# Earlier conditioning projection, finer hand-offs in the attention preparation, and one projection schedule for all GRU groups

A Trainium2 kernel in raw Bass, reviewed for correctness before it was run.

## The reference

~~~python
import numpy as np
import jax
import jax.numpy as jnp
def _softmax(x, axis=-1):
    return jax.nn.softmax(x, axis=axis)
def _gelu(x):
    return jax.nn.gelu(x, approximate=True)
def _silu(x):
    return jax.nn.silu(x)
def _sigmoid(x):
    return jax.nn.sigmoid(x)
def _layernorm(x, axis=-1, eps=1e-05):
    m = jnp.mean(x, axis=axis, keepdims=True)
    v = jnp.var(x, axis=axis, keepdims=True)
    return (x - m) / jnp.sqrt(v + eps)
def _scatter_add(tgt, idx, src, axis=0):
    return tgt.at[idx].add(src)
def _segment_sum(src, seg, n):
    return jax.ops.segment_sum(src, seg, n)
kernel_name = 'mk_cond_resid_d2_seqx_r4_c43050'
def setup_inputs(seed: int=0):
    np.random.seed(seed)
    _w = jnp.asarray
    def _rec_inputs():
        import jax
        import jax.numpy as jnp
        _rk = jax.random.key(seed)
        x = -0.000125 + 0.9999 * jax.random.normal(jax.random.fold_in(_rk, 1), (64, 64, 256), jnp.float32)
        _lenS = 64 - jax.random.randint(jax.random.fold_in(_rk, 7), (64,), 0, max(1, 64 // 4) + 1, jnp.int32)
        _lenS2 = 64 - jax.random.randint(jax.random.fold_in(_rk, 8), (64,), 0, max(1, 64 // 4) + 1, jnp.int32)
        cond_1024 = 0.00782532 + 1.00527 * jax.random.normal(jax.random.fold_in(_rk, 11), (64, 256), jnp.float32)
        return (x, cond_1024)
    x, cond_1024 = _rec_inputs()
    def _L0_cond_setup():
        import jax, jax.numpy as jnp
        import numpy as np
        B, S, D = (8, 1024, 256)
        H = 16
        HD = D // H
        ACT_DIM = 256
        key = jax.random.key(seed)
        ks = jax.random.split(key, 10)
        s = 0.02
        return {'hidden_states': jax.random.normal(ks[0], (B, S, D), jnp.float32), 'activation': jax.random.normal(ks[1], (B, ACT_DIM), jnp.float32), 'W_q': jax.random.normal(ks[2], (D, D), jnp.float32) * s, 'b_q': jnp.zeros((D,), jnp.float32), 'W_kv': jax.random.normal(ks[3], (ACT_DIM, 2 * D), jnp.float32) * s, 'b_kv': jnp.zeros((2 * D,), jnp.float32), 'no_op_k': jax.random.normal(ks[4], (1, H, 1, HD), jnp.float32) * s, 'no_op_v': jax.random.normal(ks[5], (1, H, 1, HD), jnp.float32) * s, 'W_proj': jax.random.normal(ks[6], (D, D), jnp.float32) * s, 'b_proj': jnp.zeros((D,), jnp.float32)}
    _L0_cond_all = _L0_cond_setup()
    _L0_cond_in = {k: v for k, v in _L0_cond_all.items() if k in ('W_q', 'b_q', 'W_kv', 'b_kv', 'no_op_k', 'no_op_v', 'W_proj', 'b_proj')}
    del _L0_cond_all
    def _L1_cond_setup():
        import jax, jax.numpy as jnp
        import numpy as np
        B, T, D_IN, V_IN, E = (64, 128, 256, 256, 256)
        key = jax.random.key(seed)
        ks = jax.random.split(key, 16)
        s = 0.01
        return {'video': jax.random.normal(ks[0], (B, V_IN), jnp.float32), 'seq': jax.random.normal(ks[1], (B, T, D_IN), jnp.float32), 'W_z': jax.random.normal(ks[2], (D_IN, E), jnp.float32) * s, 'U_z': jax.random.normal(ks[3], (E, E), jnp.float32) * s, 'C_z': jax.random.normal(ks[4], (V_IN, E), jnp.float32) * s, 'b_z': jnp.zeros((E,), jnp.float32), 'W_r': jax.random.normal(ks[5], (D_IN, E), jnp.float32) * s, 'U_r': jax.random.normal(ks[6], (E, E), jnp.float32) * s, 'C_r': jax.random.normal(ks[7], (V_IN, E), jnp.float32) * s, 'b_r': jnp.zeros((E,), jnp.float32), 'W': jax.random.normal(ks[8], (D_IN, E), jnp.float32) * s, 'U': jax.random.normal(ks[9], (E, E), jnp.float32) * s, 'C': jax.random.normal(ks[10], (V_IN, E), jnp.float32) * s, 'b': jnp.zeros((E,), jnp.float32)}
    _L1_cond_all = _L1_cond_setup()
    _L1_cond_in = {k: v for k, v in _L1_cond_all.items() if k in ('W_z', 'U_z', 'C_z', 'b_z', 'W_r', 'U_r', 'C_r', 'b_r', 'W', 'U', 'C', 'b')}
    del _L1_cond_all
    return {'x': x, 'cond_1024': cond_1024, 'L0_cond_W_q': _L0_cond_in['W_q'], 'L0_cond_b_q': _L0_cond_in['b_q'], 'L0_cond_W_kv': _L0_cond_in['W_kv'], 'L0_cond_b_kv': _L0_cond_in['b_kv'], 'L0_cond_no_op_k': _L0_cond_in['no_op_k'], 'L0_cond_no_op_v': _L0_cond_in['no_op_v'], 'L0_cond_W_proj': _L0_cond_in['W_proj'], 'L0_cond_b_proj': _L0_cond_in['b_proj'], 'L1_cond_W_z': _L1_cond_in['W_z'], 'L1_cond_U_z': _L1_cond_in['U_z'], 'L1_cond_C_z': _L1_cond_in['C_z'], 'L1_cond_b_z': _L1_cond_in['b_z'], 'L1_cond_W_r': _L1_cond_in['W_r'], 'L1_cond_U_r': _L1_cond_in['U_r'], 'L1_cond_C_r': _L1_cond_in['C_r'], 'L1_cond_b_r': _L1_cond_in['b_r'], 'L1_cond_W': _L1_cond_in['W'], 'L1_cond_U': _L1_cond_in['U'], 'L1_cond_C': _L1_cond_in['C'], 'L1_cond_b': _L1_cond_in['b']}
def reference(x, cond_1024, L0_cond_W_q, L0_cond_b_q, L0_cond_W_kv, L0_cond_b_kv, L0_cond_no_op_k, L0_cond_no_op_v, L0_cond_W_proj, L0_cond_b_proj, L1_cond_W_z, L1_cond_U_z, L1_cond_C_z, L1_cond_b_z, L1_cond_W_r, L1_cond_U_r, L1_cond_C_r, L1_cond_b_r, L1_cond_W, L1_cond_U, L1_cond_C, L1_cond_b):
    import jax
    import jax.numpy as jnp
    def _L0_cond_ref(hidden_states, activation, W_q, b_q, W_kv, b_kv, no_op_k, no_op_v, W_proj, b_proj):
        import jax, jax.numpy as jnp
        import numpy as np
        B, S, D = (8, 1024, 256)
        H = 16
        HD = D // H
        ACT_DIM = 256
        b = hidden_states.shape[0]
        q = hidden_states @ W_q + b_q
        q = q.reshape(b, -1, H, HD).transpose(0, 2, 1, 3)
        kv = activation @ W_kv + b_kv
        k1, v1 = (kv[:, :D], kv[:, D:])
        k1 = k1.reshape(b, 1, H, HD).transpose(0, 2, 1, 3)
        v1 = v1.reshape(b, 1, H, HD).transpose(0, 2, 1, 3)
        k = jnp.concatenate([jnp.broadcast_to(no_op_k, (b, H, 1, HD)), k1], axis=2)
        v = jnp.concatenate([jnp.broadcast_to(no_op_v, (b, H, 1, HD)), v1], axis=2)
        scores = jnp.einsum('bhsd,bhkd->bhsk', q, k)
        w = jax.nn.softmax(scores, axis=-1)
        attn = jnp.einsum('bhsk,bhkd->bhsd', w, v)
        attn = attn.transpose(0, 2, 1, 3).reshape(b, -1, D)
        out = attn @ W_proj + b_proj
        return out
    def _L1_cond_ref(video, seq, W_z, U_z, C_z, b_z, W_r, U_r, C_r, b_r, W, U, C, b):
        import jax, jax.numpy as jnp
        import numpy as np
        B, T, D_IN, V_IN, E = (64, 128, 256, 256, 256)
        vz = video @ C_z + b_z
        vr = video @ C_r + b_r
        vh = video @ C + b
        xz = jnp.einsum('btd,de->bte', seq, W_z)
        xr = jnp.einsum('btd,de->bte', seq, W_r)
        xh = jnp.einsum('btd,de->bte', seq, W)
        def step(h, xs):
            xzt, xrt, xht = xs
            z = jax.nn.sigmoid(xzt + h @ U_z + vz)
            r = jax.nn.sigmoid(xrt + h @ U_r + vr)
            hh = jnp.tanh(xht + r * h @ U + vh)
            h_new = (1.0 - z) * h + z * hh
            return (h_new, h_new)
        h0 = jnp.zeros((seq.shape[0], U.shape[0]), seq.dtype)
        xs = (jnp.swapaxes(xz, 0, 1), jnp.swapaxes(xr, 0, 1), jnp.swapaxes(xh, 0, 1))
        _, out_t = jax.lax.scan(step, h0, xs)
        return jnp.swapaxes(out_t, 0, 1)
    x = x + _L0_cond_ref(x, cond_1024, L0_cond_W_q, L0_cond_b_q, L0_cond_W_kv, L0_cond_b_kv, L0_cond_no_op_k, L0_cond_no_op_v, L0_cond_W_proj, L0_cond_b_proj)
    x = x + _L1_cond_ref(cond_1024, x, L1_cond_W_z, L1_cond_U_z, L1_cond_C_z, L1_cond_b_z, L1_cond_W_r, L1_cond_U_r, L1_cond_C_r, L1_cond_b_r, L1_cond_W, L1_cond_U, L1_cond_C, L1_cond_b)
    return x
_drawn_inputs = setup_inputs
def setup_inputs(seed=0):
    import zlib
    import numpy as np
    out = dict(_drawn_inputs(seed))
    spreads = {'L0_cond_b_q': (0.0, 0.8),
     'L0_cond_b_kv': (0.0, 0.464),
     'L0_cond_b_proj': (0.0, 0.1),
     'L1_cond_b_z': (0.0, 2.0),
     'L1_cond_b_r': (0.0, 2.0),
     'L1_cond_b': (0.0, 0.1)}
    factors = {'L0_cond_W_q': 5.168,
     'L0_cond_no_op_k': 8.0,
     'L0_cond_no_op_v': 8.0,
     'L1_cond_W_z': 7.153,
     'L1_cond_U_z': 44.773,
     'L1_cond_C_z': 8.0,
     'L1_cond_W_r': 24.194,
     'L1_cond_U_r': 64.0,
     'L1_cond_C_r': 8.0,
     'L1_cond_U': 4.192}
    for name, (base, spread) in spreads.items():
        noise = np.random.default_rng([zlib.crc32(name.encode()), seed]).standard_normal(out[name].shape)
        drawn = base * np.exp(spread * noise) if base else spread * noise
        out[name] = jnp.asarray(drawn.astype(out[name].dtype))
    for name, factor in factors.items():
        out[name] = (out[name] * factor).astype(out[name].dtype)
    return out
~~~

## The kernel before

This version passed the check below.

~~~python
from contextlib import ExitStack
import concourse.bass as bass
from concourse import mybir
F32 = mybir.dt.float32
F32R = mybir.dt.float32r
F16 = mybir.dt.float16
I32 = mybir.dt.int32
BF16 = mybir.dt.bfloat16
ALU = mybir.AluOpType
ACT = mybir.ActivationFunctionType
P = 128
HEADS = 16
HALF = 8
GB = 8
TS = 16
GS = 4
BQ, NK, NV, BKV, BP, BZ, BR, BC = 0, 2, 4, 6, 10, 12, 14, 16
VECTORS = 18
H_SCALE = 2.0 ** 10
U_TOP = 2.0 ** 14
WARM_UP = 10
Z, R, C = 0, 1, 2
def build(nc, x, condT_vectors, consts, W_qT, W_kv, W_proj, W_z, U_z, C_z, W_r, U_r, C_r, W, U, C_, out):
    B, T, D = x.shape
    KC = D // P
    G = B // GB
    SLICES = T // TS
    PAIRS = TS // 2
    HD = D // HEADS
    assert B == 64 and KC == 2 and HD * HALF == P and GB * HEADS == P and G == 8
    with ExitStack() as ctx:
        def sb(name, shape, dt=F32):
            return ctx.enter_context(nc.sbuf_tensor(name, shape, dt))
        def sem(name):
            return ctx.enter_context(nc.semaphore(name))
        ps = ctx.enter_context(nc.psum_tensor("ps", [P, 8, 512], F32))
        cst = sb("cst", [P, P + HALF + GB])
        ident = cst[:, 0:P]
        head_mask = cst[:, P:P + HALF]
        batch_mask = cst[:, P + HALF:]
        small = sb("small", [P, KC * B + VECTORS])
        condT = small[:, 0:KC * B].rearrange("p (k b) -> p k b", k=KC)
        bias = small[:, KC * B:]
        wqT = sb("wqT", [P, 2, D])
        wkv = sb("wkv", [P, KC, 2 * D])
        wp = sb("wp", [P, KC, D])
        w_in = [sb(f"w_in{g}", [P, KC, D]) for g in range(3)]
        w_rec = [sb(f"w_rec{g}", [P, KC, D]) for g in range(3)]
        w_hi = [sb(f"w_hi{g}", [P, KC, D], F32R) for g in range(3)]
        w_lo = [sb(f"w_lo{g}", [P, KC, D], F32R) for g in range(3)]
        u_part = {g: [sb(f"u{g}_{n}", [P, KC, D], F16 if g == Z else BF16) for n in range(2 if g == Z else 3)]
                  for g in (Z, R, C)}
        w_cond = [sb(f"w_cond{g}", [P, KC, D]) for g in range(3)]
        xn = sb("xn", [P, 2, PAIRS, D])
        kv_off = sb("kv_off", [P, 4])
        dkv = sb("dkv", [P, 4, B])
        blk = sb("blk", [P, 4, B, HALF])
        dq = sb("dq", [P, KC, G, 2, GB * HALF])
        s_off = sb("s_off", [P, G])
        nproj = sb("nproj", [P, G, D])
        x_off = sb("x_off", [P, KC])
        vcond = sb("vcond", [P, 3, KC, B])
        zeros = sb("zeros", [P, 512], BF16)
        xT = sb("xT", [P, KC, T, B])
        x_hi = sb("x_hi", [P, 2, KC, GS * B], F32R)
        x_lo = sb("x_lo", [P, 2, KC, GS * B], F32R)
        w1 = sb("w1", [P, G, TS * GB])
        w1m = sb("w1m", [P, G, TS * GB])
        hs = sb("hs", [P, 2, KC, B])
        h16 = [sb(f"h16_{n}", [P, KC, B], F16) for n in range(2)]
        r_g = sb("r_g", [P, KC, B])
        z_g = sb("z_g", [P, KC, B])
        c_g = sb("c_g", [P, KC, B])
        rh = sb("rh", [P, KC, B])
        rh16 = [sb(f"rh16_{n}", [P, KC, B], F16) for n in range(2)]
        u_max = sb("u_max", [P, 1])
        u_top = sb("u_top", [P, 1])
        u_pow = sb("u_pow", [P, 1])
        u_scale = sb("u_scale", [P, 1])
        scale = sb("scale", [P, 1])
        unscale = sb("unscale", [P, 1])
        keep = sb("keep", [P, KC, B])
        zc = sb("zc", [P, KC, B])
        y = sb("y", [P, 2, KC, 2, B])
        small_in = sem("small_in")
        wkv_in = [sem("wk_in"), sem("wv_in")]
        attn_in = sem("attn_in")
        x_in = [sem(f"x_in{s}") for s in range(SLICES)]
        gate_in = [sem("gate_in_z"), sem("gate_in_r"), sem("gate_in_c")]
        uz_in = sem("uz_in")
        cond_w_in = sem("cond_w_in")
        out_done = sem("out_done")
        kv_ready = sem("kv_ready")
        pe_prep = sem("pe_prep")
        act_prep = sem("act_prep")
        dve_prep = sem("dve_prep")
        turn_ready = sem("turn_ready")
        xT_act = sem("xT_act")
        xT_dve = sem("xT_dve")
        score_ready = sem("score_ready")
        w1_ready = sem("w1_ready")
        w1m_ready = sem("w1m_ready")
        attn_ready = sem("attn_ready")
        x1_ready = sem("x1_ready")
        zeros_ready = sem("zeros_ready")
        v_ready = sem("v_ready")
        seeded = [sem("seeded_z"), sem("seeded_r"), sem("seeded_c")]
        hs_ready = sem("hs_ready")
        h16_ready = [[sem(f"h16_{n}_ready{k}") for k in range(KC)] for n in range(2)]
        r_pre = [sem(f"r_pre{k}") for k in range(KC)]
        z_pre = [sem(f"z_pre{k}") for k in range(KC)]
        c_pre = [sem(f"c_pre{k}") for k in range(KC)]
        r_ready = [sem(f"r_ready{k}") for k in range(KC)]
        z_ready = sem("z_ready")
        c_ready = [sem(f"c_ready{k}") for k in range(KC)]
        rh_ready = sem("rh_ready")
        rh16_ready = [[sem(f"rh16_{n}_ready{k}") for k in range(KC)] for n in range(2)]
        x_used = sem("x_used")
        u_max_ready = sem("u_max_ready")
        u_top_ready = sem("u_top_ready")
        scale_ready = sem("scale_ready")
        x_hi_ready = sem("x_hi_ready")
        x_lo_ready = sem("x_lo_ready")
        split = sem("split")
        w_split = sem("w_split")
        zc_ready = [sem(f"zc_ready{k}") for k in range(KC)]
        y_ready = sem("y_ready")
        yT_ready = sem("yT_ready")
        o_ready = sem("o_ready")
        GATE_BANK = {Z: 2, C: 4, R: 6}
        YT_BANK = 0
        GROUPS = T // GS
        assert GROUPS % 2 == 0 and GROUPS >= 4
        def gate(g, m, par, v, n=1):
            at = (par * GS + v) * B
            return ps[:, GATE_BANK[g] + m, at:at + n * B]
        def gate_both(g, par, v, n=1):
            at = (par * GS + v) * B
            return ps[:, GATE_BANK[g]:GATE_BANK[g] + KC, at:at + n * B]
        def x1_of(grp, k):
            return xT[:, k, bass.ds(grp * GS, GS), :].rearrange("p t b -> p (t b)")
        def pair_of(p):
            return xT[:, :, bass.ds(2 * p, 2), :].rearrange("p k t b -> p k (t b)")
        def n_blocks(n):
            for g in range(2):
                for j in range(2):
                    yield (g, j, nproj[j * 64:(j + 1) * 64, 2 * n + g, :],
                           ps[g * 64:(g + 1) * 64, n, j * D:(j + 1) * D])
        def value(eng, v):
            return v if isinstance(v, int) else eng.snap(v)
        def groups(eng, body):
            body(0, 0, first=True)
            with eng.Fori(0, GROUPS // 2 - 1) as i:
                body(2 * i + 1, 1)
                body(2 * i + 2, 0)
            body(GROUPS - 1, 1, last=True)
        block = ctx.enter_context(nc.Block())
        @block.sync
        def _(sp):
            def weights(src, dst, arrived):
                sp.dma_start(dst[:], src.rearrange("(k p) n -> p k n", p=P)).then_inc(arrived, 16)
            def load_x(s):
                for q in range(2):
                    src = x[:, s * TS:(s + 1) * TS, :].rearrange("b (i q) d -> q b i d", q=2)[q]
                    sp.dma_start(xn[q * B:(q + 1) * B, s % 2], src).then_inc(x_in[s], 16)
            sp.dma_start(small[:], condT_vectors).then_inc(small_in, 16)
            sp.dma_start(cst[:], consts).then_inc(small_in, 16)
            weights(W_qT, wqT, attn_in)
            weights(W_proj, wp, attn_in)
            weights(U_z, w_rec[Z], uz_in)
            load_x(0)
            for g, w, u in ((R, W_r, U_r), (C, W, U)):
                weights(w, w_in[g], gate_in[g])
                weights(u, w_rec[g], gate_in[g])
            load_x(1)
            weights(W_z, w_in[Z], gate_in[Z])
            for g, w in ((R, C_r), (Z, C_z), (C, C_)):
                weights(w, w_cond[g], cond_w_in)
            for s in range(2, SLICES):
                sp.wait_ge(turn_ready, 4 * (s - 1))
                load_x(s)
            with sp.Fori(0, T // 2) as pair:
                sp.wait_ge(o_ready, pair + 1)
                for q in range(2):
                    dst = out.rearrange("b (i q) (k e) -> q b i k e", q=2, k=KC)[q][:, bass.ds(pair, 1)]
                    src = pair_of(pair)[q * B:(q + 1) * B]
                    sp.dma_start(dst.rearrange("b i k e -> b (i k) e"), src).then_inc(out_done, 16)
            sp.wait_ge(out_done, 16 * T)
        @block.tensor
        def _(pe):
            mm = nc.tensor.matmul
            pe.wait_ge(zeros_ready, 1)
            for _ in range(WARM_UP):
                mm(ps[:, 2, :], zeros[:, 0:P], zeros[:], start=True, stop=True)
            pe.wait_ge(small_in, 16 * 2)
            for o in range(4):
                if o % 2 == 0:
                    pe.wait_ge(wkv_in[o // 2], 16)
                for k in range(KC):
                    i = mm(ps[:, o // 2, (o % 2) * B:(o % 2 + 1) * B], wkv[:, k, o * P:(o + 1) * P], condT[:, k, :],
                           start=(k == 0), stop=(k == KC - 1))
                if o % 2:
                    i.then_inc(kv_ready, 1)
            pe.wait_ge(attn_in, 16 * 2)
            pe.wait_ge(dve_prep, 3)
            for k in range(KC):
                for j in range(2):
                    for n in range(2):
                        i = mm(ps[:, 4 + 2 * k + j, n * 256:(n + 1) * 256], wqT[:, j, k * P:(k + 1) * P],
                               blk[:, j, n * B // 2:(n + 1) * B // 2, :], start=True, stop=True)
                    i.then_inc(pe_prep, 1)
                    if k == 0:
                        for jj in range(2):
                            mm(ps[:, 3, j:j + 1], wp[:, jj, j * P:(j + 1) * P], bias[:, NV + jj:NV + jj + 1],
                               start=(jj == 0), stop=(jj == 1))
                    if (k, j) != (1, 1):
                        for g in range(G)[3 * (2 * k + j):3 * (2 * k + j + 1)]:
                            for jj in range(2):
                                mm(ps[jj * 64:(jj + 1) * 64, 3, 8 + g:9 + g], blk[:, jj, g * GB:(g + 1) * GB, :],
                                   bias[:, BQ + jj:BQ + jj + 1], start=True, stop=True)
            pe.wait_ge(dve_prep, 5)
            for n in range(G // 2):
                if n == 3:
                    pe.wait_ge(dve_prep, 6)
                for j in range(2):
                    i = mm(ps[:, n, j * D:(j + 1) * D], blk[:, 2 + j, 2 * n * GB:2 * (n + 1) * GB, :],
                           wp[:, j, :], start=True, stop=True)
                i.then_inc(pe_prep, 1)
            def turn(s, half):
                pe.wait_ge(x_in[s], 32)
                for q in (2 * half, 2 * half + 1):
                    if q == 0 and s == 0:
                        pe.wait_ge(act_prep, 3)
                    elif q % 2 == 0:
                        pe.wait_ge(xT_act, 2 * s + half)
                    elif 2 * s + half:
                        pe.wait_ge(xT_dve, 2 * s + half)
                    for k in range(KC):
                        for p in range(2):
                            i = nc.tensor.transpose(
                                ps[:, q % 2, k * 256 + p * P:k * 256 + (p + 1) * P],
                                xn[:, s % 2, 2 * q + p, k * P:(k + 1) * P], ident)
                    i.then_inc(turn_ready, 1)
            turn(0, 0)
            turn(0, 1)
            pe.wait_ge(dve_prep, 7)
            pe.wait_ge(cond_w_in, 16 * 3)
            for g in range(3):
                for m in range(KC):
                    for k in range(KC):
                        i = mm(ps[:, 6, (g * KC + m) * B:(g * KC + m + 1) * B],
                               w_cond[g][:, k, m * P:(m + 1) * P], condT[:, k, :],
                               start=(k == 0), stop=(k == KC - 1))
            i.then_inc(pe_prep, 1)
            pe.wait_ge(dve_prep, 9)
            for s in range(SLICES):
                pe.wait_ge(xT_act, 2 * s + 2)
                pe.wait_ge(xT_dve, 2 * s + 2)
                if s:
                    pe.wait_ge(w1_ready, G * s)
                for g in range(G):
                    for k in range(KC):
                        i = mm(ps[:, 2 + g // 4, (g % 4) * P:(g % 4 + 1) * P], dq[:, k, g],
                               xT[:, k, s * TS:(s + 1) * TS, g * GB:(g + 1) * GB],
                               start=(g % 4 == 0 and k == 0), stop=(k == KC - 1), skip_group_check=True)
                    if g % 4 == 3:
                        i.then_inc(score_ready, 1)
                for gh in range(2):
                    if s < SLICES - 1:
                        turn(s + 1, gh)
                    pe.wait_ge(w1m_ready, 2 * s + gh + 1)
                    for m in range(KC):
                        if gh == 0 and m == 0 and s:
                            pe.wait_ge(x1_ready, 4 * s)
                        if gh == 1 and m == 0 and s == 0:
                            pe.wait_ge(v_ready, 1)
                        bank = ps[:, 4 + gh * 2 + m].rearrange("p (t c) -> p t c", c=4 * GB)
                        for gl in range(4):
                            i = mm(bank[:, :, gl * GB:(gl + 1) * GB],
                                   nproj[:, gh * 4 + gl, m * P:(m + 1) * P], w1m[:, gh * 4 + gl],
                                   start=(gl == 0), stop=True, skip_group_check=True)
                        i.then_inc(attn_ready, 1)
            def add(dst, lhsT, rhs):
                return mm(dst, lhsT, rhs, start=False, stop=False, skip_group_check=True)
            PASSES = [(m, k, n) for ns in ((0, 1), (2,)) for m in range(KC) for k in range(KC) for n in ns]
            C_PASSES = [(1, 0, 0), (1, 0, 1), (0, 0, 0), (0, 0, 1), (0, 0, 2), (1, 0, 2),
                        (1, 1, 0), (0, 1, 0), (0, 1, 1), (0, 1, 2), (1, 1, 1), (1, 1, 2)]
            assert sorted(C_PASSES) == sorted(PASSES)
            def passes(g, which):
                return (C_PASSES if g == C else PASSES)[which]
            def project(g, which, par):
                for m, k, n in passes(g, which):
                    w, xp = ((w_hi, x_hi), (w_lo, x_hi), (w_hi, x_lo))[n]
                    i = add(gate(g, m, par, 0, GS), w[g][:, k, m * P:(m + 1) * P], xp[:, par, k])
                return i
            def recur(g, par, v, n, blocks, parts, ready, one_more, done=None):
                for m in range(KC):
                    for k in blocks:
                        if m == 0:
                            pe.wait_ge(ready[n][k], one_more)
                        for w in range(len(u_part[g]) - n):
                            i = add(gate(g, m, par, v), u_part[g][w][:, k, m * P:(m + 1) * P], parts[n][:, k])
                    if done:
                        i.then_inc(done[m], 1)
            WHILE_RH = [None, slice(0, 2), slice(5, 7), slice(10, 12)]
            WHILE_H = [((R, slice(0, 8)),),
                       ((R, slice(8, 12)), (Z, slice(0, 1)), (C, slice(2, 5))),
                       ((Z, slice(1, 6)), (C, slice(7, 10))),
                       ((Z, slice(6, 12)),)]
            WHILE_H_FIRST = [(),
                             ((R, slice(0, 8)),),
                             ((R, slice(8, 12)), (Z, slice(0, 2)), (C, slice(2, 5)), (C, slice(7, 10))),
                             ((Z, slice(2, 12)),)]
            def group(grp, par, first=False, last=False):
                for v in range(GS):
                    one_more = value(pe, GS * grp + v + 1)
                    if not (first and v == 0):
                        recur(R, par, v, 0, (0,), h16, h16_ready, one_more)
                        if v == 1 and not last:
                            pe.wait_ge(seeded[Z], grp + 2)
                        recur(Z, par, v, 0, (0,), h16, h16_ready, one_more)
                        recur(R, par, v, 0, (1,), h16, h16_ready, one_more)
                        recur(R, par, v, 1, (0, 1), h16, h16_ready, one_more, r_pre)
                        recur(Z, par, v, 0, (1,), h16, h16_ready, one_more)
                        recur(Z, par, v, 1, (0, 1), h16, h16_ready, one_more, z_pre)
                    if not (first and v < 2):
                        pair = 2 * grp + v // 2 - 1
                        if v % 2 == 0:
                            pe.wait_ge(y_ready, 2 * pair + 2)
                            if not first:
                                pe.wait_ge(o_ready, pair)
                        i = nc.tensor.transpose(ps[:, YT_BANK, (v % 2) * P:(v % 2 + 1) * P],
                                                y[:, (v // 2 + 1) % 2, v % 2].rearrange("p t b -> p (t b)"), ident)
                        if v % 2:
                            i.then_inc(yT_ready, 1)
                    if WHILE_RH[v] and not last:
                        project(C, WHILE_RH[v], 1 - par)
                    if not (first and v == 0):
                        if v == 0:
                            pe.wait_ge(seeded[C], grp + 2)
                        recur(C, par, v, 0, (0,), rh16, rh16_ready, one_more)
                        recur(C, par, v, 0, (1,), rh16, rh16_ready, one_more)
                        recur(C, par, v, 1, (0, 1), rh16, rh16_ready, one_more, c_pre)
                    if not last:
                        if v == GS - 1:
                            pe.wait_ge(seeded[R], grp + 3)
                        for g, which in (WHILE_H_FIRST if first else WHILE_H)[v]:
                            if v == 0:
                                pe.wait_ge(x_hi_ready, KC * (grp + 2))
                            if v == 1 and g == R:
                                pe.wait_ge(x_lo_ready, KC * (grp + 2))
                            if g == Z:
                                pe.wait_ge(z_ready, one_more)
                            if g == C:
                                pe.wait_ge(c_ready[max(m for m, k, n in passes(g, which))], one_more)
                            i = project(g, which, 1 - par)
                        if v == GS - 1:
                            i.then_inc(x_used, 1)
            pe.wait_ge(x_lo_ready, 2 * KC)
            pe.wait_ge(w_split, 6)
            pe.wait_ge(seeded[Z], 1)
            project(Z, slice(0, 12), 0).then_inc(z_pre[KC - 1], 1)
            pe.wait_ge(seeded[C], 2)
            project(C, slice(0, 10), 0).then_inc(c_pre[0], 1)
            project(C, slice(10, 12), 0).then_inc(c_pre[1], 1)
            pe.wait_ge(seeded[R], 2)
            project(R, slice(0, 12), 0).then_inc(x_used, 1)
            groups(pe, group)
            pe.wait_ge(y_ready, T)
            pe.wait_ge(o_ready, T // 2 - 1)
            for k in range(KC):
                i = nc.tensor.transpose(ps[:, YT_BANK, k * P:(k + 1) * P],
                                        y[:, 1, k].rearrange("p t b -> p (t b)"), ident)
            i.then_inc(yT_ready, 1)
        @block.scalar
        def _(act):
            for n, cols in enumerate((slice(0, D), slice(D, 2 * D))):
                act.dma_start(wkv[:, :, cols], W_kv.rearrange("(k p) n -> p k n", p=P)[:, :, cols]
                              ).then_inc(wkv_in[n], 16)
            nc.scalar.preload_act_table(ACT.Sigmoid)
            act.wait_ge(pe_prep, 2)
            nc.scalar.copy(dq[:, 0, :, 0, :], ps[:, 4].rearrange("p (g n) -> p g n", g=G))
            nc.scalar.copy(dq[:, 0, :, 1, :], ps[:, 5].rearrange("p (g n) -> p g n", g=G)).then_inc(act_prep, 1)
            for n in range(2):
                act.wait_ge(pe_prep, 5 + n)
                for g, j, dst, src in n_blocks(n):
                    i = nc.scalar.copy(dst, src)
                i.then_inc(act_prep, 1)
            def turned(s):
                for q in (0, 2):
                    act.wait_ge(turn_ready, 4 * s + q + 1)
                    nc.scalar.copy(
                        xT[:, :, bass.ds(s * TS + 4 * q, 4), :].rearrange("p k t b -> p k (t b)"),
                        ps[:, 0].rearrange("p (k n) -> p k n", k=KC)).then_inc(xT_act, 1)
            def softmax(s, gh):
                for g in range(4 * gh, 4 * gh + 4):
                    if g % 4 == 0:
                        act.wait_ge(score_ready, 2 * s + g // 4 + 1)
                    nc.scalar.activation(w1[:, g], ps[:, 2 + g // 4, (g % 4) * P:(g % 4 + 1) * P],
                                         ACT.Sigmoid, bias=s_off[:, g:g + 1]).then_inc(w1_ready, 1)
            def round_x1(grp, par, k):
                nc.scalar.copy(x_hi[:, par, k], x1_of(grp, k)).then_inc(x_hi_ready, 1)
            turned(0)
            act.wait_ge(dve_prep, 6)
            with act.Fori(0, SLICES - 1) as s:
                softmax(s, 0)
                softmax(s, 1)
                turned(s + 1)
            act.wait_ge(x1_ready, 4)
            for grp in range(2):
                for k in range(KC):
                    round_x1(grp, grp, k)
            softmax(SLICES - 1, 0)
            softmax(SLICES - 1, 1)
            def seed(g, par):
                nc.scalar.copy(
                    gate_both(g, par, 0, GS).rearrange("p k (t b) -> p k t b", t=GS),
                    vcond[:, g].rearrange("p k (u b) -> p k u b", u=1).broadcast_to([P, KC, GS, B])
                ).then_inc(seeded[g], 1)
            act.wait_ge(v_ready, 2)
            act.wait_ge(w1_ready, G * SLICES)
            seed(Z, 0)
            act.wait_ge(x1_ready, 4 * (SLICES - 1) + 2)
            for par in range(2):
                seed(C, par)
            def copy_pair(pair):
                act.wait_ge(yT_ready, pair + 1)
                nc.scalar.copy(pair_of(pair), ps[:, YT_BANK, 0:D].rearrange("p (k e) -> p k e", k=KC)
                               ).then_inc(o_ready, 1)
            def group(grp, par, first=False, last=False):
                for v in range(GS):
                    one_more = value(act, GS * grp + v + 1)
                    if v == 0 and not (first or last):
                        act.wait_ge(x_used, grp)
                        round_x1(grp + 1, 1 - par, 0)
                    if not (first and v == 0):
                        for m in range(KC):
                            act.wait_ge(r_pre[m], one_more)
                            nc.scalar.activation(r_g[:, m], gate(R, m, par, v), ACT.Sigmoid,
                                                 scale=1 / H_SCALE).then_inc(r_ready[m], 1)
                    if v == 0 and not (first or last):
                        round_x1(grp + 1, 1 - par, 1)
                    act.wait_ge(z_pre[KC - 1], one_more)
                    nc.scalar.activation(z_g[:], gate_both(Z, par, v), ACT.Sigmoid,
                                         scale=unscale[:, 0:1]).then_inc(z_ready, 1)
                    if first and v == 0:
                        act.wait_ge(x1_ready, 4 * SLICES)
                        for slots in range(2):
                            seed(R, slots)
                    if v == GS - 1 and not last:
                        act.wait_ge(r_ready[KC - 1], one_more)
                        seed(R, par)
                    for m in range(KC):
                        act.wait_ge(c_pre[m], one_more)
                        nc.scalar.activation(c_g[:, m], gate(C, m, par, v), ACT.Tanh,
                                             scale=1 / H_SCALE).then_inc(c_ready[m], 1)
                    if v == 0 and not last:
                        seed(Z, 1 - par)
                    if v == GS - 1 and not last:
                        act.wait_ge(c_ready[KC - 1], one_more)
                        seed(C, par)
                    if v % 2 and not (first and v < 2):
                        copy_pair(2 * grp + v // 2 - 1)
            groups(act, group)
            copy_pair(T // 2 - 1)
        @block.vector
        def _(dve):
            def per_column(v, n):
                return v.rearrange("p (c u) -> p c u", u=1).broadcast_to([P, v.shape[1], n])
            nc.vector.memset(zeros[:], 0.0).then_inc(zeros_ready, 1)
            nc.vector.memset(hs[:, 1], 0.0).then_inc(hs_ready, 1)
            dve.sem_inc(rh_ready, 1)
            for k in range(KC):
                dve.sem_inc(r_pre[k], 1)
                dve.sem_inc(r_ready[k], 1)
                for n in range(2):
                    dve.sem_inc(h16_ready[n][k], 1)
                    dve.sem_inc(rh16_ready[n][k], 1)
            dve.wait_ge(small_in, 16 * 2)
            nc.vector.tensor_tensor(kv_off[:], bias[:, BKV:BKV + 4], bias[:, NK:NK + 4],
                                    ALU.subtract).then_inc(dve_prep, 1)
            dve.wait_ge(dve_prep, 1)
            for n, rows in enumerate((slice(0, 2), slice(2, 4))):
                dve.wait_ge(kv_ready, n + 1)
                nc.vector.tensor_tensor(dkv[:, rows], ps[:, n, 0:2 * B].rearrange("p (o b) -> p o b", o=2),
                                        per_column(kv_off[:, rows], B), ALU.add).then_inc(dve_prep, 1)
                dve.wait_ge(dve_prep, 2 + 2 * n)
                for o in (2 * n, 2 * n + 1):
                    i = nc.vector.tensor_tensor(
                        blk[:, o], per_column(dkv[:, o], HALF),
                        head_mask.rearrange("p (u h) -> p u h", u=1).broadcast_to([P, B, HALF]), ALU.mult)
                i.then_inc(dve_prep, 1)
            dve.wait_ge(uz_in, 16)
            nc.vector.tensor_reduce(u_max[:], w_rec[Z][:].rearrange("p k n -> p (k n)"), mybir.AxisListType.X,
                                    ALU.max, apply_absolute_value=True).then_inc(u_max_ready, 1)
            dve.wait_ge(pe_prep, 4)
            nc.vector.tensor_copy(s_off[:], ps[:, 3, 8:8 + G])
            nc.vector.tensor_tensor(x_off[:], ps[:, 3, 0:KC], bias[:, BP:BP + KC],
                                    ALU.add).then_inc(dve_prep, 1)
            for j in range(2):
                i = nc.vector.tensor_copy(dq[:, 1, :, j, :], ps[:, 6 + j].rearrange("p (g n) -> p g n", g=G))
            i.then_inc(dve_prep, 1)
            dve.wait_ge(u_top_ready, 1)
            nc.vector.tensor_scalar(u_pow[:].bitcast(I32), u_top[:].bitcast(I32), 0x7F800000, None,
                                    ALU.bitwise_and).then_inc(scale_ready, 1)
            dve.wait_ge(scale_ready, 1)
            nc.vector.tensor_scalar(unscale[:], u_pow[:], 2.0 ** -40, 1 / (U_TOP * H_SCALE),
                                    ALU.max, ALU.mult).then_inc(scale_ready, 1)
            dve.wait_ge(scale_ready, 2)
            nc.vector.reciprocal(scale[:], unscale[:]).then_inc(scale_ready, 1)
            dve.wait_ge(scale_ready, 3)
            nc.vector.tensor_scalar(u_scale[:], scale[:], 1 / H_SCALE, None, ALU.mult).then_inc(scale_ready, 1)
            def n_copy(n):
                dve.wait_ge(pe_prep, 7 + n)
                for g, j, dst, src in n_blocks(2 + n):
                    i = nc.vector.tensor_copy(dst, src)
                i.then_inc(dve_prep, 1)
            def turned(s, q):
                dve.wait_ge(turn_ready, 4 * s + q + 1)
                nc.vector.tensor_copy(
                    xT[:, :, bass.ds(s * TS + 4 * q, 4), :].rearrange("p k t b -> p k (t b)"),
                    ps[:, 1].rearrange("p (k n) -> p k n", k=KC)).then_inc(xT_dve, 1)
            def mask(s, gh):
                dve.wait_ge(w1_ready, G * s + 4 * gh + 4)
                nc.vector.tensor_tensor(
                    w1m[:, 4 * gh:4 * gh + 4].rearrange("p g (t b) -> p (g t) b", b=GB),
                    w1[:, 4 * gh:4 * gh + 4].rearrange("p g (t b) -> p (g t) b", b=GB),
                    batch_mask.rearrange("p (u b) -> p u b", u=1).broadcast_to([P, 4 * TS, GB]),
                    ALU.mult).then_inc(w1m_ready, 1)
            def block_of(s, gh, m):
                return slice(None), m, bass.ds(s * TS, TS), slice(4 * GB * gh, 4 * GB * (gh + 1))
            def residual(s):
                for gh in range(2):
                    for m in range(KC):
                        dve.wait_ge(attn_ready, 4 * s + 2 * gh + m + 1)
                        cols = xT[block_of(s, gh, m)]
                        nc.vector.scalar_tensor_tensor(
                            out=cols, in0=ps[:, 4 + 2 * gh + m].rearrange("p (t c) -> p t c", t=TS),
                            scalar=x_off[:, m:m + 1], in1=cols,
                            op0=ALU.add, op1=ALU.add).then_inc(x1_ready, 1)
            def rest_of_x1(grp, par, k):
                dve.wait_ge(x_hi_ready, KC * grp + k + 1)
                nc.vector.tensor_tensor(x_lo[:, par, k], x1_of(grp, k), x_hi[:, par, k].bitcast(F32),
                                        ALU.subtract).then_inc(x_lo_ready, 1)
            n_copy(0)
            turned(0, 1)
            n_copy(1)
            turned(0, 3)
            dve.wait_ge(pe_prep, 9)
            nc.vector.tensor_tensor(
                vcond[:].rearrange("p g k b -> p (g k) b"),
                ps[:, 6, 0:6 * B].rearrange("p (o b) -> p o b", o=6),
                per_column(bias[:, BZ:BZ + 6], B), ALU.add).then_inc(v_ready, 1)
            dve.wait_ge(v_ready, 1)
            for g in range(3):
                i = nc.vector.tensor_scalar(vcond[:, g], vcond[:, g],
                                            scale[:, 0:1] if g == Z else H_SCALE, None, ALU.mult)
            i.then_inc(v_ready, 1)
            with dve.Fori(0, SLICES - 1) as s:
                for gh in range(2):
                    mask(s, gh)
                    turned(s + 1, 2 * gh + 1)
                residual(s)
            for grp in range(2):
                for k in range(KC):
                    rest_of_x1(grp, grp, k)
            for gh in range(2):
                mask(SLICES - 1, gh)
            residual(SLICES - 1)
            def in_parts(whole, a, b, op, whole_ready, parts, parts_ready, count, before=None):
                for k in range(KC):
                    dve.wait_ge(*((zc_ready[k], before) if a is zc else (r_ready[k], count)))
                    if k == KC - 1:
                        nc.vector.tensor_tensor(whole, a[:], b, op).then_inc(whole_ready, 1)
                    nc.vector.tensor_tensor(parts[0][:, k], a[:, k], b[:, k], op).then_inc(parts_ready[0][k], 1)
                for k in range(KC):
                    dve.wait_ge(whole_ready if k == 0 else parts_ready[0][k], count)
                    nc.vector.tensor_tensor(parts[1][:, k], whole[:, k], parts[0][:, k],
                                            ALU.subtract).then_inc(parts_ready[1][k], 1)
            def group(grp, par, first=False, last=False):
                for v in range(GS):
                    t = GS * grp + v
                    one_more, two_more = value(dve, t + 1), value(dve, t + 2)
                    now, prev = hs[:, v % 2], hs[:, (v + 1) % 2]
                    if not (first and v == 0):
                        in_parts(rh[:], r_g, prev, ALU.mult, rh_ready, rh16, rh16_ready, one_more)
                    if v == 0 and not (first or last):
                        rest_of_x1(grp + 1, 1 - par, 0)
                    dve.wait_ge(z_ready, one_more)
                    nc.vector.scalar_tensor_tensor(out=keep[:], in0=z_g[:], scalar=1.0, in1=prev,
                                                   op0=ALU.subtract, op1=ALU.mult)
                    for k in range(KC):
                        dve.wait_ge(c_ready[k], one_more)
                        nc.vector.scalar_tensor_tensor(out=zc[:, k], in0=z_g[:, k], scalar=H_SCALE, in1=c_g[:, k],
                                                       op0=ALU.mult, op1=ALU.mult).then_inc(zc_ready[k], 1)
                    in_parts(now, zc, keep[:], ALU.subtract, hs_ready, h16, h16_ready, two_more, one_more)
                    slot = v // 2
                    if v % 2 == 0 and not first:
                        dve.wait_ge(yT_ready, 2 * grp + slot - 1)
                    nc.vector.scalar_tensor_tensor(
                        out=y[:, slot, :, v % 2], in0=now, scalar=1 / H_SCALE,
                        in1=xT[:, :, bass.ds(t, 1), :].rearrange("p k t b -> p k (t b)"),
                        op0=ALU.mult, op1=ALU.add).then_inc(y_ready, 1)
                    if v == 0 and not (first or last):
                        rest_of_x1(grp + 1, 1 - par, 1)
            groups(dve, group)
        @block.gpsimd
        def _(pool):
            tt, copy = nc.gpsimd.tensor_tensor, nc.gpsimd.tensor_copy
            done = [0]
            def after(i):
                i.then_inc(split, 1)
                done[0] += 1
                pool.wait_ge(split, done[0])
            pool.wait_ge(u_max_ready, 1)
            nc.gpsimd.partition_all_reduce(u_top[:], u_max[:], P, bass.bass_isa.ReduceOp.max
                                           ).then_inc(u_top_ready, 1)
            for g in (R, C, Z):
                pool.wait_ge(gate_in[g], 16 if g == Z else 16 * 2)
                if g == Z:
                    pool.wait_ge(scale_ready, 4)
                    nc.gpsimd.tensor_scalar(w_rec[g][:], w_rec[g][:], u_scale[:, 0:1], None, ALU.mult)
                after(nc.gpsimd.tensor_scalar(w_in[g][:], w_in[g][:], scale[:, 0:1] if g == Z else H_SCALE,
                                              None, ALU.mult))
                after(copy(w_hi[g][:], w_in[g][:]))
                tt(w_lo[g][:], w_in[g][:], w_hi[g][:].bitcast(F32), ALU.subtract).then_inc(w_split, 1)
                for part in u_part[g][:-1]:
                    after(copy(part[:], w_rec[g][:]))
                    if part is u_part[Z][0]:
                        tt(u_part[g][-1][:], w_rec[g][:], part[:], ALU.subtract).then_inc(w_split, 1)
                    else:
                        after(tt(w_rec[g][:], w_rec[g][:], part[:], ALU.subtract))
                if g != Z:
                    copy(u_part[g][-1][:], w_rec[g][:]).then_inc(w_split, 1)
_VECTORS = ["L0_cond_b_q", "L0_cond_no_op_k", "L0_cond_no_op_v", "L0_cond_b_kv", "L0_cond_b_proj",
            "L1_cond_b_z", "L1_cond_b_r", "L1_cond_b"]
_MATRICES = ["L0_cond_W_kv", "L0_cond_W_proj", "L1_cond_W_z", "L1_cond_U_z", "L1_cond_C_z",
             "L1_cond_W_r", "L1_cond_U_r", "L1_cond_C_r", "L1_cond_W", "L1_cond_U", "L1_cond_C"]
def kernel(**inputs):
    import numpy as np
    import concourse.bacc as bacc
    from concourse.bass_utils import run_bass_kernel_spmd
    nc = bacc.Bacc("TRN2", target_bir_lowering=False, num_devices=1)
    arrays, args = {}, []
    def give(name, a):
        a = np.ascontiguousarray(a)
        arrays[name] = a
        args.append(nc.dram_tensor(name, a.shape, mybir.dt.from_np(a.dtype), kind="ExternalInput").ap())
    x, cond = np.asarray(inputs["x"]), np.asarray(inputs["cond_1024"])
    give("in_x", x)
    blocks = [cond[:, k * P:(k + 1) * P].T for k in range(cond.shape[1] // P)]
    blocks += [np.asarray(inputs[name]).reshape(-1, P).T for name in _VECTORS]
    give("in_cond_vectors", np.concatenate(blocks, axis=1))
    p = np.arange(P)
    give("in_consts", np.concatenate([np.eye(P), p[:, None] // 16 == np.arange(HALF),
                                      p[:, None] // HALF % GB == np.arange(GB)], axis=1).astype(np.float32))
    give("in_W_qT", np.asarray(inputs["L0_cond_W_q"]).T)
    for name in _MATRICES:
        give("in_" + name, np.asarray(inputs[name]))
    args.append(nc.dram_tensor("out_0", x.shape, F32, kind="ExternalOutput").ap())
    build(nc, *args)
    r = run_bass_kernel_spmd(nc, [arrays], core_ids=[0])
    return r.results[0]["out_0"]
~~~

## The change

The change shortens the serial start of the kernel. The three conditioning matrices are loaded earlier, and their product is formed in PSUM bank 2 right after the key/value product, so it no longer has to wait for bank 6 late in the preparation. A new semaphore `blk_ready` lets the tensor engine start on each masked key block as soon as that block exists, and the last copy of the projected values moves behind the second transpose copy. The special `WHILE_H_FIRST` table is dropped, so the first group projects its successor on the same schedule as every other group.

~~~diff
--- before.py
+++ after.py
@@ -89,8 +89,9 @@
         gate_in = [sem("gate_in_z"), sem("gate_in_r"), sem("gate_in_c")]
         uz_in = sem("uz_in")
         cond_w_in = sem("cond_w_in")
         out_done = sem("out_done")
+        blk_ready = sem("blk_ready")
         kv_ready = sem("kv_ready")
         pe_prep = sem("pe_prep")
         act_prep = sem("act_prep")
         dve_prep = sem("dve_prep")
@@ -102,8 +103,9 @@
         w1m_ready = sem("w1m_ready")
         attn_ready = sem("attn_ready")
         x1_ready = sem("x1_ready")
         zeros_ready = sem("zeros_ready")
+        v_made = sem("v_made")
         v_ready = sem("v_ready")
         seeded = [sem("seeded_z"), sem("seeded_r"), sem("seeded_c")]
         hs_ready = sem("hs_ready")
         h16_ready = [[sem(f"h16_{n}_ready{k}") for k in range(KC)] for n in range(2)]
@@ -164,8 +166,10 @@
                     src = x[:, s * TS:(s + 1) * TS, :].rearrange("b (i q) d -> q b i d", q=2)[q]
                     sp.dma_start(xn[q * B:(q + 1) * B, s % 2], src).then_inc(x_in[s], 16)
             sp.dma_start(small[:], condT_vectors).then_inc(small_in, 16)
             sp.dma_start(cst[:], consts).then_inc(small_in, 16)
+            for g, w in ((R, C_r), (Z, C_z), (C, C_)):
+                weights(w, w_cond[g], cond_w_in)
             weights(W_qT, wqT, attn_in)
             weights(W_proj, wp, attn_in)
             weights(U_z, w_rec[Z], uz_in)
             load_x(0)
@@ -173,10 +177,8 @@
                 weights(w, w_in[g], gate_in[g])
                 weights(u, w_rec[g], gate_in[g])
             load_x(1)
             weights(W_z, w_in[Z], gate_in[Z])
-            for g, w in ((R, C_r), (Z, C_z), (C, C_)):
-                weights(w, w_cond[g], cond_w_in)
             for s in range(2, SLICES):
                 sp.wait_ge(turn_ready, 4 * (s - 1))
                 load_x(s)
             with sp.Fori(0, T // 2) as pair:
@@ -200,29 +202,37 @@
                     i = mm(ps[:, o // 2, (o % 2) * B:(o % 2 + 1) * B], wkv[:, k, o * P:(o + 1) * P], condT[:, k, :],
                            start=(k == 0), stop=(k == KC - 1))
                 if o % 2:
                     i.then_inc(kv_ready, 1)
+            pe.wait_ge(cond_w_in, 16 * 3)
+            for g in range(3):
+                for m in range(KC):
+                    for k in range(KC):
+                        i = mm(ps[:, 2, (g * KC + m) * B:(g * KC + m + 1) * B],
+                               w_cond[g][:, k, m * P:(m + 1) * P], condT[:, k, :],
+                               start=(k == 0), stop=(k == KC - 1))
+            i.then_inc(v_made, 1)
             pe.wait_ge(attn_in, 16 * 2)
-            pe.wait_ge(dve_prep, 3)
-            for k in range(KC):
-                for j in range(2):
+            for j in range(2):
+                pe.wait_ge(blk_ready, j + 1)
+                for k in range(KC):
                     for n in range(2):
                         i = mm(ps[:, 4 + 2 * k + j, n * 256:(n + 1) * 256], wqT[:, j, k * P:(k + 1) * P],
                                blk[:, j, n * B // 2:(n + 1) * B // 2, :], start=True, stop=True)
                     i.then_inc(pe_prep, 1)
                     if k == 0:
                         for jj in range(2):
                             mm(ps[:, 3, j:j + 1], wp[:, jj, j * P:(j + 1) * P], bias[:, NV + jj:NV + jj + 1],
                                start=(jj == 0), stop=(jj == 1))
-                    if (k, j) != (1, 1):
-                        for g in range(G)[3 * (2 * k + j):3 * (2 * k + j + 1)]:
-                            for jj in range(2):
-                                mm(ps[jj * 64:(jj + 1) * 64, 3, 8 + g:9 + g], blk[:, jj, g * GB:(g + 1) * GB, :],
-                                   bias[:, BQ + jj:BQ + jj + 1], start=True, stop=True)
-            pe.wait_ge(dve_prep, 5)
+                        for g in range(G):
+                            mm(ps[j * 64:(j + 1) * 64, 3, 8 + g:9 + g], blk[:, j, g * GB:(g + 1) * GB, :],
+                               bias[:, BQ + j:BQ + j + 1], start=True, stop=True)
+            pe.wait_ge(blk_ready, 4)
             for n in range(G // 2):
+                if n == 2:
+                    pe.wait_ge(v_ready, 1)
                 if n == 3:
-                    pe.wait_ge(dve_prep, 6)
+                    pe.wait_ge(dve_prep, 4)
                 for j in range(2):
                     i = mm(ps[:, n, j * D:(j + 1) * D], blk[:, 2 + j, 2 * n * GB:2 * (n + 1) * GB, :],
                            wp[:, j, :], start=True, stop=True)
                 i.then_inc(pe_prep, 1)
@@ -242,24 +252,17 @@
                                 xn[:, s % 2, 2 * q + p, k * P:(k + 1) * P], ident)
                     i.then_inc(turn_ready, 1)
             turn(0, 0)
             turn(0, 1)
-            pe.wait_ge(dve_prep, 7)
-            pe.wait_ge(cond_w_in, 16 * 3)
-            for g in range(3):
-                for m in range(KC):
-                    for k in range(KC):
-                        i = mm(ps[:, 6, (g * KC + m) * B:(g * KC + m + 1) * B],
-                               w_cond[g][:, k, m * P:(m + 1) * P], condT[:, k, :],
-                               start=(k == 0), stop=(k == KC - 1))
-            i.then_inc(pe_prep, 1)
-            pe.wait_ge(dve_prep, 9)
+            pe.wait_ge(dve_prep, 6)
             for s in range(SLICES):
                 pe.wait_ge(xT_act, 2 * s + 2)
                 pe.wait_ge(xT_dve, 2 * s + 2)
                 if s:
                     pe.wait_ge(w1_ready, G * s)
                 for g in range(G):
+                    if s == 0 and g == 4:
+                        pe.wait_ge(dve_prep, 7)
                     for k in range(KC):
                         i = mm(ps[:, 2 + g // 4, (g % 4) * P:(g % 4 + 1) * P], dq[:, k, g],
                                xT[:, k, s * TS:(s + 1) * TS, g * GB:(g + 1) * GB],
                                start=(g % 4 == 0 and k == 0), stop=(k == KC - 1), skip_group_check=True)
@@ -271,10 +274,8 @@
                     pe.wait_ge(w1m_ready, 2 * s + gh + 1)
                     for m in range(KC):
                         if gh == 0 and m == 0 and s:
                             pe.wait_ge(x1_ready, 4 * s)
-                        if gh == 1 and m == 0 and s == 0:
-                            pe.wait_ge(v_ready, 1)
                         bank = ps[:, 4 + gh * 2 + m].rearrange("p (t c) -> p t c", c=4 * GB)
                         for gl in range(4):
                             i = mm(bank[:, :, gl * GB:(gl + 1) * GB],
                                    nproj[:, gh * 4 + gl, m * P:(m + 1) * P], w1m[:, gh * 4 + gl],
@@ -306,12 +307,8 @@
             WHILE_H = [((R, slice(0, 8)),),
                        ((R, slice(8, 12)), (Z, slice(0, 1)), (C, slice(2, 5))),
                        ((Z, slice(1, 6)), (C, slice(7, 10))),
                        ((Z, slice(6, 12)),)]
-            WHILE_H_FIRST = [(),
-                             ((R, slice(0, 8)),),
-                             ((R, slice(8, 12)), (Z, slice(0, 2)), (C, slice(2, 5)), (C, slice(7, 10))),
-                             ((Z, slice(2, 12)),)]
             def group(grp, par, first=False, last=False):
                 for v in range(GS):
                     one_more = value(pe, GS * grp + v + 1)
                     if not (first and v == 0):
@@ -343,9 +340,9 @@
                         recur(C, par, v, 1, (0, 1), rh16, rh16_ready, one_more, c_pre)
                     if not last:
                         if v == GS - 1:
                             pe.wait_ge(seeded[R], grp + 3)
-                        for g, which in (WHILE_H_FIRST if first else WHILE_H)[v]:
+                        for g, which in WHILE_H[v]:
                             if v == 0:
                                 pe.wait_ge(x_hi_ready, KC * (grp + 2))
                             if v == 1 and g == R:
                                 pe.wait_ge(x_lo_ready, KC * (grp + 2))
@@ -377,9 +374,9 @@
             for n, cols in enumerate((slice(0, D), slice(D, 2 * D))):
                 act.dma_start(wkv[:, :, cols], W_kv.rearrange("(k p) n -> p k n", p=P)[:, :, cols]
                               ).then_inc(wkv_in[n], 16)
             nc.scalar.preload_act_table(ACT.Sigmoid)
-            act.wait_ge(pe_prep, 2)
+            act.wait_ge(pe_prep, 3)
             nc.scalar.copy(dq[:, 0, :, 0, :], ps[:, 4].rearrange("p (g n) -> p g n", g=G))
             nc.scalar.copy(dq[:, 0, :, 1, :], ps[:, 5].rearrange("p (g n) -> p g n", g=G)).then_inc(act_prep, 1)
             for n in range(2):
                 act.wait_ge(pe_prep, 5 + n)
@@ -400,9 +397,9 @@
                                          ACT.Sigmoid, bias=s_off[:, g:g + 1]).then_inc(w1_ready, 1)
             def round_x1(grp, par, k):
                 nc.scalar.copy(x_hi[:, par, k], x1_of(grp, k)).then_inc(x_hi_ready, 1)
             turned(0)
-            act.wait_ge(dve_prep, 6)
+            act.wait_ge(dve_prep, 4)
             with act.Fori(0, SLICES - 1) as s:
                 softmax(s, 0)
                 softmax(s, 1)
                 turned(s + 1)
@@ -483,14 +480,19 @@
             for n, rows in enumerate((slice(0, 2), slice(2, 4))):
                 dve.wait_ge(kv_ready, n + 1)
                 nc.vector.tensor_tensor(dkv[:, rows], ps[:, n, 0:2 * B].rearrange("p (o b) -> p o b", o=2),
                                         per_column(kv_off[:, rows], B), ALU.add).then_inc(dve_prep, 1)
-                dve.wait_ge(dve_prep, 2 + 2 * n)
+                dve.wait_ge(dve_prep, 2 + n)
                 for o in (2 * n, 2 * n + 1):
-                    i = nc.vector.tensor_tensor(
+                    nc.vector.tensor_tensor(
                         blk[:, o], per_column(dkv[:, o], HALF),
-                        head_mask.rearrange("p (u h) -> p u h", u=1).broadcast_to([P, B, HALF]), ALU.mult)
-                i.then_inc(dve_prep, 1)
+                        head_mask.rearrange("p (u h) -> p u h", u=1).broadcast_to([P, B, HALF]),
+                        ALU.mult).then_inc(blk_ready, 1)
+            dve.wait_ge(v_made, 1)
+            nc.vector.tensor_tensor(
+                vcond[:].rearrange("p g k b -> p (g k) b"),
+                ps[:, 2, 0:6 * B].rearrange("p (o b) -> p o b", o=6),
+                per_column(bias[:, BZ:BZ + 6], B), ALU.add).then_inc(v_ready, 1)
             dve.wait_ge(uz_in, 16)
             nc.vector.tensor_reduce(u_max[:], w_rec[Z][:].rearrange("p k n -> p (k n)"), mybir.AxisListType.X,
                                     ALU.max, apply_absolute_value=True).then_inc(u_max_ready, 1)
             dve.wait_ge(pe_prep, 4)
@@ -543,15 +545,10 @@
                 nc.vector.tensor_tensor(x_lo[:, par, k], x1_of(grp, k), x_hi[:, par, k].bitcast(F32),
                                         ALU.subtract).then_inc(x_lo_ready, 1)
             n_copy(0)
             turned(0, 1)
+            turned(0, 3)
             n_copy(1)
-            turned(0, 3)
-            dve.wait_ge(pe_prep, 9)
-            nc.vector.tensor_tensor(
-                vcond[:].rearrange("p g k b -> p (g k) b"),
-                ps[:, 6, 0:6 * B].rearrange("p (o b) -> p o b", o=6),
-                per_column(bias[:, BZ:BZ + 6], B), ALU.add).then_inc(v_ready, 1)
             dve.wait_ge(v_ready, 1)
             for g in range(3):
                 i = nc.vector.tensor_scalar(vcond[:, g], vcond[:, g],
                                             scale[:, 0:1] if g == Z else H_SCALE, None, ALU.mult)
~~~

## The check

The check is the build for the chip, then a run in the instruction-level simulator with its race detector on. The run must end, and the outputs must be finite and agree with the reference within bounds. The ways it can end:

A. it passes
B. a data race: two accesses to the same memory (SBUF, PSUM or DRAM) that nothing orders, a PSUM bank conflict among them
C. a semaphore race: a wait that different increments can meet, or an increment or clear that is not ordered with a wait and can change what the wait sees
D. deadlock or hang: instructions wait on each other for ever, whether the build finds the cycle, the simulator stops, or the run times out
E. NaN or inf turns up in an output or on the way
F. wrong values: finite, but they differ from the reference by more than the check allows
G. a read of memory that was never written or still holds another tile's data, or an access out of bounds
H. the build refuses the kernel: no space, an operand or instruction that the hardware rules do not allow, or a check of the builder such as low-precision accumulation
I. the chip stops the program with an error

## The review, before the run

The riskiest part is the renumbering of `dve_prep` and `pe_prep`, then the reuse of bank 2, then the loss of `WHILE_H_FIRST`.

**`dve_prep`.** Increments in DVE order are `kv_off` 1, `dkv` 2 and 3, `s_off`/`x_off` 4, `dq[:, 1]` 5, `n_copy(0)` 6, `n_copy(1)` 7.
- DVE's own `dve.wait_ge(dve_prep, 2 + n)` asks for 2 and 3, which matches.
- ACT waits for 4 before it uses `s_off`.
- PE waits for 4 before it overwrites bank 3 at `n == 3`. It waits for 6 before scores enter bank 2, and for 7 at `s == 0 and g == 4` before they enter bank 3.
- The wait for 7 also covers `nproj` groups 6 and 7, read only in `gh == 1`.
- The wait for 6 covers `dq[:, 1]` and DVE's reads of banks 6 and 7. This makes it safe to remove the old `v_ready` wait before the attention matmuls.

**`pe_prep`.** With j outside k, the order is bank 4, 6, 5, 7.
- ACT reads banks 4 and 5, and its wait was raised to 3.
- DVE reads banks 3, 6 and 7 at 4. Both halves of `s_off` and both columns of `x_off` are issued before the increment on bank 7.
- The value products give 5 to 8. ACT waits for 5 and 6, `n_copy` for 7 and 8. The old ninth increment and its wait are both gone.

**`blk_ready`.** Four increments come from one in-order engine, and PE waits for 1, 2 and 4. Block j is complete at j + 1. Count 4 also implies that DVE has read banks 0 and 1, because each block waits for its `dkv`.

**Bank 2.** Before the Z seeds, the writers are the warm-up, the conditioning product, value product n=2, then scores.
- DVE reads the conditioning product after `v_made`; PE overwrites it only after `pe.wait_ge(v_ready, 1)`.
- DVE reads n=2 before `dve_prep` 6.
- Each of the six column groups finishes both k passes before the next start flag. As the Trainium skill's PSUM page says, a start clears the bank's bits and not its data, so finished columns survive.

**Other banks.** While PE writes scores g 0 to 3 in bank 2, DVE may copy bank 3. These are different banks, so no collision. Transposes into banks 0 and 1 wait for `act_prep` 3.

**`vcond`.** It is written under `v_ready` 1, scaled in place after that wait and after `scale_ready` 3, and read by ACT at `v_ready` 2.

**Deadlock.** The conditioning loads depend on nothing. DVE waits for `v_made` only after its blocks, and PE produces it before it needs any block. DVE does `turned(0, 3)` then `n_copy(1)`. PE needs `xT_dve` 2 and then `dve_prep` 7, while `pe_prep` 8 is already issued. There is no cycle.

**First group, least trusted.** At v=0, PE now projects `(R, slice(0, 8))` into parity 1 of banks 6 and 7.
- `pe.wait_ge(seeded[R], 2)` before `groups` means ACT has already seeded both parities.
- ACT reads no R gate at v=0, so no bank collision.
- `x_hi_ready` and `x_lo_ready` are both 4 from the start-up rounding of groups 0 and 1.
- At v=1, `(Z, slice(0, 1))` follows `pe.wait_ge(seeded[Z], grp + 2)`, that is 2. ACT reaches 2 with `seed(Z, 1 - par)` at v=0. The `z_ready` wait for 2 keeps ACT's read of Z apart from the write.
- Every C slice in `WHILE_H` has m=0 and waits for `c_ready[0]`.
- Coverage is R 8+4, Z 1+5+6, C 2+3+2+3+2: twelve passes each, once.
- `x_used` still rises after the last projection of the group, so the later rewrite of `x_hi` and `x_lo` stays ordered.

**Numerics and shapes.** `s_off` keeps its operands: j replaces jj, with the same 64-partition output halves. Accumulation order within each gate bank is unchanged. `cond_w_in` reaches 48 and `attn_in` 32, as waited for. No SBUF tensor is added, only two semaphores.

Chances: A 93%, B 2%, C 1%, D 1%, E 0.5%, F 1%, G 0.5%, H 0.5%, I 0.5%.

Forecast: A.

## The result

The version passed the check.

## Which parts matter

Each of these was run through the same check:

- the change without its part at lines 168 to 207 (from `weights(W_qT, wqT, attn_in)`) of the kernel before: deadlocked ("DeadlockException: Deadlock detected! / simulate(): machine quiescent with 47 timeline(s) still parked — deadlock: /   core 0 I-1670: parked on SemWait { wait: SyncWait { sync_type: semaphore, id: 119, ant_name: Some("turn_ready"), wait_mode: sem_ge_imm, wait_value: Some(1), wait_reg: None }, receive_overhead_ns: 8 }")
- the change without its part at lines 216 to 255 (from `if (k, j) != (1, 1):`) of the kernel before: failed with a data race ("RaceCondition: Single-core race (core 0) / READ(blk) without proper synchronization with prior op WRITE(blk) which is DVE instruction #6, but this READ is only synchronized with DVE instructions through #5. / Prior Instruction I-2098 : DVE TensorTensor out=[dt.float32@blk_set+512:[[2048, 128], [1, 512]]] in=[dt.float32@dkv_set+64:[[256, 128], [1, 64], [0, 8]], dt.float32@cst_set+128:[[144, 128], [0, 64], [1, 8]]] op=AluOpType.mult  update:S[blk_ready]++1")
- the change without its part at lines 404 to 553 (from `act.wait_ge(dve_prep, 6)`) of the kernel before: deadlocked ("DeadlockException: Deadlock detected! / simulate(): machine quiescent with 70 timeline(s) still parked — deadlock: /   core 0 I-149: parked on DeviceAcquire { device: Engine { engine: PE, component: WAIT_STAGE }, role: OTHER, parts: DeviceParts { mask: 65535, mode: 0 } }")

## Why

The pass rests on renumbered counters, one reused bank and a merged schedule. Three runs with a part left out decide some of these points.

**The conditioning product and `v_made`.** In DVE's code, `dve.wait_ge(v_made, 1)` stands after the four block writes. In PE's code, `i.then_inc(v_made, 1)` stands before the first `blk_ready` wait, and the matrices it needs are loaded without any wait.

The run without lines 168 to 207 removes that increment.
- By the code, DVE then parks on `v_made`, before its `v_ready` increment.
- PE passes n=0 and n=1 of the value products (`pe_prep` 5 and 6) and stops at `pe.wait_ge(v_ready, 1)`, which precedes `turn(0, 0)`.
- ACT has passed its `pe_prep` waits and stands at `turned(0)`, whose first wait is `turn_ready` 1. That is the wait printed.

**`blk_ready`.** Block o gives count o + 1, and PE waits for `j + 1` and then 4. With j outermost, the `s_off` matmuls must read no block past `blk[:, j]`.

The run without lines 216 to 255 restores the inner `jj` loop, so at (k, j) = (0, 0) PE reads `blk[:, 1]` after waiting only for count 1. The tool names exactly that write. `blk_set+512` is 64 × 8 elements, the start of block 1, and PE is ordered only through #5. Counting two memsets, `kv_off`, the first `dkv` and block 0 gives 5, so block 1 is #6. Had that version run on, its restored wait for `dve_prep` 9 could not be met, because DVE now stops at 7 (not run).

The run without lines 404 to 553 removes the `blk_ready` increments. PE's first wait that nothing meets is `pe.wait_ge(blk_ready, j + 1)`. DVE's wait for `pe_prep` 4 comes later in its own code and needs PE to go on. The printed line shows a PE instruction that cannot enter the wait stage, which fits. It does not print the holder.

**Bank 2.** PE writes the conditioning product, then the n=2 product, then scores. `pe.wait_ge(v_ready, 1)` orders DVE's read before the second write, and `pe.wait_ge(dve_prep, 6)` orders `n_copy(0)` before the third. Dropping the first wait would leave an unordered overwrite (not run). The second has a backup: PE also waits for `xT_dve` 2 before the scores, and DVE, an in-order engine, gives that count in `turned(0, 3)`, after `n_copy(0)`.

**Bank 3.** `n == 3` waits for `dve_prep` 4, after `s_off` and `x_off` are read. Scores for g=4 wait for 7, after `n_copy(1)`, which also completes `nproj` for groups 6 and 7. A wait of 6 there would let scores meet the copy (not run).

**`pe_prep`.** The new bank order is 4, 6, 5, 7, so ACT's wait had to go from 2 to 3. Left at 2, ACT could read bank 5 too early (not run).

**First group.** `WHILE_H` at v=0 projects R passes 0 to 7, which use only `x_hi`. Both R parities are seeded by the wait for 2 before `groups`. At v=1 the Z pass follows `seeded[Z]` 2 and `z_ready` 2. Within each bank the pass order is the same as in the old table, so the sums keep their order.

No run isolates the schedule change or ACT's new count. For these only the full pass and the code speak.

## On a chip

The pass says nothing of the time saved; no timing is shown. The gate sums still add onto ScalarE seeds with `start=False`, so on a chip they need PSUM's `has_written` bits to be set by earlier matmuls. The skill page on PSUM says engine writes do not change those bits, and by the code the last scores refill bank 2 after the conditioning product has left it.

## The review in hindsight

The forecast was right. The deciding step was listing `dve_prep` as 1 to 7 and `pe_prep` as 1 to 8 and matching every wait to a new number, together with the `blk_ready` line "Block j is complete at j + 1".

Two of the left-out runs stop at the hand-offs it traced, `v_made` and `blk_ready`, and the third is a read of block 1 under a wait for block 0. The review mentions the swap behind that third run only as "j replaces jj", under shapes. It did not say that this swap is also what keeps the read behind its wait.

It called the first group the least trusted place. That place held, and no run tested it alone.

## What to carry to other kernels

When one counter is split into several, write out every increment in order and check every remaining wait against the new totals. A producer and a consumer changed on one side only deadlocked here. When loops are interchanged so that work can start on a partial result, check that each inner read touches only what the finer wait covers; an inner loop still reading both blocks was a data race. When a product moves to another PSUM bank, list that bank's writers in order and find a wait between each read and the next write.
